# A change to a kernel

A Trainium2 kernel in Tile for eight cores. Each change is traced through the code before it is run; then its result is given, and at the end why.

## The inputs

From the reference program:

~~~python
kernel_name = 'mk_cond_seq_d2_seqx_r4_20015c'
~~~

The reference program's inputs, by name, type and shape, before any split over the cores:

~~~text
x: bfloat16 [8, 512, 288]
cond_1152: bfloat16 [8, 288]
L0_cond_P: bfloat16 [288, 64]
L0_cond_W: bfloat16 [2016, 288]
L0_cond_b: bfloat16 [2016]
L1_cond_w_adaln: bfloat16 [288, 1728]
L1_cond_b_adaln: bfloat16 [1728]
L1_cond_w_qkv: bfloat16 [288, 864]
L1_cond_b_qkv: bfloat16 [864]
L1_cond_w_proj: bfloat16 [288, 288]
L1_cond_b_proj: bfloat16 [288]
L1_cond_w_gate: bfloat16 [288, 4]
L1_cond_w1: bfloat16 [4, 288, 1152]
L1_cond_b1: bfloat16 [4, 1152]
L1_cond_w2: bfloat16 [4, 1152, 288]
L1_cond_b2: bfloat16 [4, 288]
~~~

## The kernel

This version passes the check below. Parts that the changes do not touch are left out, as marked.

~~~python
import numpy as np
from concourse import mybir
import concourse.bass as bass
F = mybir.dt.float32
BF = mybir.dt.bfloat16
H = mybir.dt.float16
I32 = mybir.dt.int32
A = mybir.AluOpType
AF = mybir.ActivationFunctionType
AX = mybir.AxisListType
PSUM = bass.MemoryType.PSUM
C8 = ("core_a", "core_b", "hbm")
NEWTON = 5
PRE = 3
# ... lines 15 to 29 left out
def kernel(tc, ins, outs):
    nc = tc.nc
    V, S, T, G, SY = nc.vector, nc.scalar, nc.tensor, nc.gpsimd, nc.sync
# ... lines 33 to 36 left out
    mm = T.matmul
    x_in, cond_in = ins["x"], ins["cond_1152"]
    vdram = nc.dram_tensor("vflat", [8, 252], F, kind="Internal")
    with tc.tile_pool(name="res", bufs=1) as res, tc.tile_pool(name="wk", bufs=2) as wk:
# ... lines 41 to 43 left out
        S.dma_start(out=cond_sb[:], in_=cond_in[:, :])
# ... lines 45 to 47 left out
        S.dma_start(out=W_sb[:], in_=ins["L0_cond_W"][:, :].rearrange("(t p) c -> p t c", p=126))
# ... lines 49 to 111 left out
        on = res.tile([128, 4, 288], H, name="on")
# ... lines 113 to 117 left out
        gmsa = res.tile([128, 288], F, name="gmsa")
        gmlp = res.tile([128, 288], F, name="gmlp")
# ... lines 120 to 164 left out
        with tc.tile_pool(name="p1", bufs=2) as p1, \
             tc.tile_pool(name="ps1", bufs=1, space=PSUM) as ps1:
# ... lines 167 to 170 left out
            def at(t, fn):
                plan.append((t, seq[0], fn))
                seq[0] += 1
# ... lines 174 to 182 left out
            def v_b():
                wt_ps = ps1.tile([96, 3, 256], BF, name="wt_ps", tag="mi")
# ... lines 185 to 189 left out
                S.copy(WT[:], wt_ps[:, :, 0:252])
                sct_ps = ps1.tile([96, 3, 8], H, name="sct_ps", tag="mi2")
# ... lines 192 to 196 left out
            def v_c():
                v_ps = ps1.tile([8, 252], F, name="v_ps", tag="mi")
# ... lines 199 to 202 left out
                S.copy(vs[:], v_ps[:])
# ... lines 204 to 222 left out
            at(10.5, p_early)
            at(11.0, v_a)
            at(11.2, v_b)
            at(14.0, v_c)
            at(15.9, v_d)
            at(38.0, p_late)
            def n_gram():
                g_ps = ps1.tile([64, 64], F, name="g_ps", tag="ch")
# ... lines 231 to 241 left out
            def n_pt():
                pt_ps = ps1.tile([64, 288], BF, name="pt_ps", tag="mi2")
                for c in range(3):
                    T.transpose(out=pt_ps[:, 96 * c:96 * c + 96], in_=P_sb[:, c, :], identity=identb[0:96, 0:96])
                PT = res.tile([64, 288], F, name="PT")
                S.copy(PT[:], pt_ps[:])
                R["PTh"] = p1.tile([64, 64], H, name="PTh", bufs=1)
                G.tensor_copy(R["PTh"][:], PT[:, 0:64])
                R["PT"] = PT
            def n_init():
# ... lines 252 to 254 left out
                gd_ps = ps1.tile([64, 64], F, name="gd_ps", tag="ch")
# ... lines 256 to 261 left out
            def n_h1():
                t_ps = ps1.tile([64, 64], F, name="t_ps", tag="ch")
# ... lines 264 to 266 left out
                m_ps = ps1.tile([64, 64], F, name="m_ps", tag="ch2")
                mm(m_ps[:], lhsT=idf, rhs=idm3, start=True, stop=False)
                R["T"], R["mps"] = T_sb, m_ps
            def n_h2(half=False):
                def f():
                    Cm, m_ps = R["C"], R["mps"]
                    mm(m_ps[:], lhsT=Cm[:], rhs=R["T"][:], start=False, stop=True)
                    x_ps = ps1.tile([64, 64], F, name="x_ps", tag="xp")
                    mm(x_ps[:], lhsT=Cm[:], rhs=R["X"][:], start=True, stop=True)
                    Cn = p1.tile([64, 64], F, name="Cn", tag="Cm", bufs=3)
                    V.tensor_tensor(out=Cn[:], in0=m_ps[:], in1=cmask, op=A.mult)
                    Mn = p1.tile([64, 64], F, name="Mn", tag="Msb", bufs=2)
                    S.copy(Mn[:], m_ps[:])
                    if half:
                        R["Xh"] = p1.tile([64, 64], H, name="Xh", bufs=1)
                        R["Ch"] = p1.tile([64, 64], H, name="Ch", bufs=1)
                        S.copy(R["Xh"][:], x_ps[:])
                        V.tensor_copy(R["Ch"][:], Cn[:])
                    Xn = p1.tile([64, 64], F, name="Xn", tag="X", bufs=3)
                    S.copy(Xn[:], x_ps[:])
                    R["X"], R["C"], R["M"] = Xn, Cn, Mn
                return f
            def w_early_a():
                xt_ps = ps1.tile([64, 64], F, name="waxt", tag="mi2")
                mm(xt_ps[:], lhsT=R["Xh"][:], rhs=R["Ch"][:], start=True, stop=True)
                R["XTh"] = p1.tile([64, 64], H, name="XTh", bufs=1)
                S.copy(R["XTh"][:], xt_ps[:])
            def w_early_b():
                w_ps = ps1.tile([64, 128], F, name="waw", tag="mi2")
                mm(w_ps[:, 0:64], lhsT=R["PTh"][:], rhs=R["XTh"][:], start=True, stop=True)
                mm(w_ps[:, 64:128], lhsT=R["XTh"][:], rhs=R["PTh"][:], start=True, stop=True)
                R["wah"] = p1.tile([64, 128], H, name="waWWh", bufs=1)
                S.copy(R["wah"][:], w_ps[:])
            def n_xt(nm):
                def f():
                    xt_ps = ps1.tile([64, 64], F, name=nm + "xt", tag="xp")
                    mm(xt_ps[:], lhsT=R["X"][:], rhs=R["C"][:], start=True, stop=True)
                    XT = p1.tile([64, 64], F, name=nm + "XT", bufs=1)
                    S.copy(XT[:], xt_ps[:])
                    R[nm] = XT
                return f
            def n_w(nm, full):
                def f():
                    XT, PT = R[nm], R["PT"]
                    w_ps = ps1.tile([64, 128], F, name=nm + "w", tag="xp")
                    mm(w_ps[:, 0:64], lhsT=PT[:, 0:64], rhs=XT[:], start=True, stop=True)
                    mm(w_ps[:, 64:128], lhsT=XT[:], rhs=PT[:, 0:64], start=True, stop=True)
                    WWh = p1.tile([64, 128], H, name=nm + "WWh", bufs=1)
                    S.copy(WWh[:], w_ps[:])
                    R[nm + "h"] = WWh
                    if full:
                        WW = p1.tile([64, 128], F, name="WW", bufs=1)
                        S.copy(WW[:], w_ps[:])
                        R["WW"] = WW
                return f
            at(13.5, n_gram)
            at(14.6, n_pt)
            at(15.3, n_init)
            def x_t(k):
                def f():
                    if k == 0:
                        R["xT"] = p1.tile([96, 3, 512], BF, name="xT", bufs=1)
                    xt = ps1.tile([96, 512], BF, name="xt", tag="mi")
                    for c in range(4):
                        T.transpose(out=xt[:, 128 * c:128 * c + 128], in_=x_sb[:, c, 96 * k:96 * k + 96], identity=identb[:])
                    S.copy(R["xT"][:, k, :], xt[:])
                return f
            HS = 0.95
            t = 16.3
            for it in range(NEWTON - 1):
                if it == 2:
                    at(t - 0.1, w_early_a)
                    at(t + 0.45, w_early_b)
                at(t, n_h1)
                at(t + HS, n_h2(it == 1))
                if it < 3:
                    at(t + HS + 0.05, x_t(it))
                t += 2 * HS
            def n_check():
                d_ = p1.tile([64, 64], F, name="mchk", bufs=1)
                G.tensor_tensor(out=d_[:], in0=R["M"][:], in1=idm3, op=A.subtract)
                G.tensor_tensor(out=d_[:], in0=d_[:], in1=idf, op=A.subtract)
                G.tensor_tensor(out=d_[:], in0=d_[:], in1=d_[:], op=A.mult)
                R["mchk"] = d_
            def n_check2():
                mx_ = p1.tile([64, 1], F, name="mchx", bufs=1)
                V.tensor_reduce(out=mx_[:], in_=R["mchk"][:], axis=AX.X, op=A.add)
# ... lines 354 to 365 stand in the diff
                else:
                    mm(s_ps[:], lhsT=identh[0:64, 0:64], rhs=R[key][:], start=True, stop=False)
                state["s_ps"] = s_ps
            def sweep(key, lowout, last=False, ahead=None):
                def f():
                    if not state:
                        src = R[key]
                    else:
                        if "s_ps" not in state:
                            start_w(key)
                        s_ps = state.pop("s_ps")
                        Ln, Un = state["L"], state["U"]
                        mm(s_ps[:, 0:64], lhsT=Ln[:], rhs=Un[:], start=False, stop=False)
                        mm(s_ps[:, 64:128], lhsT=Un[:], rhs=Ln[:], start=False, stop=True)
                        if ahead:
                            start_w(ahead)
                        src = s_ps
                    v_ = p1.tile([64, 1], F, name="v_", tag="v_", bufs=3)
                    jk = p1.tile([64, 64], F, name="junk2", tag="junk")
                    V.tensor_tensor_reduce(out=jk[:], in0=src[:, 0:64], in1=idf, op0=A.mult, op1=A.add,
                                           scale=0.5, scalar=-0.5, accum_out=v_[:])
                    state["vp"], state["v"] = state.get("v"), v_
                    if last:
                        return
                    dt = H if lowout else F
                    Un = p1.tile([64, 64], dt, name="Un", tag="Un" + str(lowout))
                    V.tensor_tensor(out=Un[:], in0=src[:, 0:64], in1=mU, op=A.mult)
                    hp = p1.tile([64, 1], F, name="hp", tag="hp")
                    V.tensor_scalar(out=hp[:], in0=v_[:], scalar1=-0.5, scalar2=v_[:, 0:1], op0=A.is_ge, op1=A.add)
                    rr = p1.tile([64, 1], F, name="rr", tag="rr")
                    V.reciprocal(rr[:], hp[:])
                    Ln = p1.tile([64, 64], dt, name="Ln", tag="Ln" + str(lowout))
# ... lines 398 to 407 stand in the diff
                ts += SWEEP
            for i in range(N32):
                at(ts, sweep("WW", False, last=(i == N32 - 1), ahead="WW" if i < N32 - 1 else None))
                ts += SWEEP + 0.6
            t_s = ts
            def e_a():
                Au = R["Au"]
                Am = p1.tile([64, 64], F, name="Am", bufs=1)
                stt(Am[:], Au[:], 0.5 / (1 << SQ), mU, op1=A.mult)
                G.tensor_copy(w1_sb[0:1, 0, :, 0:1], Au[0:1, 1:5].rearrange("p (e o) -> p e o", o=1))
                G.tensor_copy(w1r[:, 0, 0:1], zcol[:])
                G.tensor_copy(w2_sb[0:1, 0:36:9, 0:1], Au[0:1, 1:5].rearrange("p (e o) -> p e o", o=1))
                for e in range(4):
                    SY.dma_start(out=w1_sb[:, :, e, :], in_=ins["L1_cond_w1"][e, 0:256].rearrange("(k p) n -> p k n", p=128))
                for r in range(3):
                    SY.dma_start(out=w1r[32 * r:32 * r + 32, :, :], in_=ins["L1_cond_w1"][:, 256:288, :].rearrange("e p n -> p e n"))
                for e in range(4):
                    SY.dma_start(out=w2_sb[:, 9 * e:9 * e + 9, :], in_=ins["L1_cond_w2"][e].rearrange("(m p) n -> p m n", p=128))
                at_ps = ps1.tile([64, 64], F, name="at_ps", tag="ex")
                T.transpose(out=at_ps[:], in_=Am[:], identity=idf)
                B = p1.tile([64, 64], F, name="B", bufs=1)
                nB = p1.tile([64, 64], F, name="nB", bufs=1)
                V.tensor_tensor(out=B[:], in0=Am[:], in1=at_ps[:], op=A.subtract)
                V.tensor_tensor(out=nB[:], in0=at_ps[:], in1=Am[:], op=A.subtract)
                R["B"], R["nB"] = B, nB
            def e_b():
                B, nB = R["B"], R["nB"]
                B2 = p1.tile([64, 64], F, name="B2", bufs=1)
                e_ps = ps1.tile([64, 128], F, name="e_ps0", tag="ex")
                mm(e_ps[:, 0:64], lhsT=nB[:], rhs=B[:], start=True, stop=True)
                S.copy(B2[:], e_ps[:, 0:64])
                R["B2"] = B2
            def e_c():
                B, B2 = R["B"], R["B2"]
                e_ps = ps1.tile([64, 128], F, name="e_ps1", tag="ex")
                mm(e_ps[:, 0:64], lhsT=B2[:], rhs=B[:], start=True, stop=True)
                mm(e_ps[:, 64:128], lhsT=B2[:], rhs=B2[:], start=True, stop=True)
                B34 = p1.tile([64, 128], F, name="B34", bufs=1)
                S.copy(B34[:], e_ps[:])
                q1 = p1.tile([64, 64], F, name="q1", bufs=1)
                e0 = p1.tile([64, 64], F, name="e0", bufs=1)
                o0 = p1.tile([64, 64], F, name="o0", bufs=1)
                LL = p1.tile([64, 128], F, name="LL", bufs=1)
                B3 = B34[:, 0:64]
                B2q = p1.tile([64, 64], F, name="B2q", bufs=1)
                B2e = p1.tile([64, 64], F, name="B2e", bufs=1)
                B3o = p1.tile([64, 64], F, name="B3o", bufs=1)
                S.activation(B2q[:], B2[:], AF.Copy, scale=1.0 / 720)
                S.activation(B2e[:], B2[:], AF.Copy, scale=0.5)
                S.activation(B3o[:], B3, AF.Copy, scale=1.0 / 6)
                G.tensor_tensor(out=q1[:], in0=B2q[:], in1=id24, op=A.add)
                G.tensor_tensor(out=e0[:], in0=B2e[:], in1=idf, op=A.add)
                G.tensor_tensor(out=o0[:], in0=B3o[:], in1=B[:], op=A.add)
                G.tensor_tensor(out=LL[:, 0:64], in0=e0[:], in1=o0[:], op=A.add)
                G.tensor_tensor(out=LL[:, 64:128], in0=e0[:], in1=o0[:], op=A.subtract)
                R["B34"], R["q1"], R["LL"] = B34, q1, LL
            def e_d1():
                B, B34, q1 = R["B"], R["B34"], R["q1"]
                B3, B4 = B34[:, 0:64], B34[:, 64:128]
                qe = p1.tile([64, 64], F, name="qe", bufs=1)
                qo = p1.tile([64, 64], F, name="qo", bufs=1)
                QQ = p1.tile([64, 128], F, name="QQ", bufs=1)
                stt(qo[:], B3, 120.0 / 5040, B[:])
                stt(qe[:], B4, 1.0 / 40320, q1[:])
                stt(QQ[:, 0:64], qo[:], 1.0 / 120, qe[:])
                stt(QQ[:, 64:128], qo[:], -1.0 / 120, qe[:])
                R["QQ"] = QQ
            def e_d2():
                e_ps = ps1.tile([64, 128], F, name="e_ps2", tag="ex")
                mm(e_ps[:], lhsT=R["B34"][:, 64:128], rhs=R["QQ"][:], start=True, stop=True)
                RR = p1.tile([64, 128], F, name="RR", tag="RR")
                V.tensor_tensor(out=RR[:], in0=e_ps[:], in1=R["LL"][:], op=A.add)
                R["RR"] = RR
            def e_q(last):
                def f():
                    RR = R["RR"]
                    e_ps = ps1.tile([64, 128], F, name="e_ps3", tag="ex")
                    if not last:
                        mm(e_ps[:, 0:64], lhsT=RR[:, 64:128], rhs=RR[:, 0:64], start=True, stop=True)
                    mm(e_ps[:, 64:128], lhsT=RR[:, 0:64], rhs=RR[:, 64:128], start=True, stop=True)
                    if last:
                        FT = res.tile([64, 64], F, name="FT")
                        V.tensor_tensor(out=FT[:], in0=e_ps[:, 64:128], in1=idf, op=A.subtract)
                        R["FT"] = FT
                    else:
                        RRn = p1.tile([64, 128], F, name="RRn", tag="RR")
# ... lines 494 to 505 stand in the diff
            def a_so():
                sO = p1.tile([96, 3], H, name="sO", bufs=1)
                S.activation(sO[:].unsqueeze(2), R["scT"][:, :, bass.ds(pid, 1)], AF.Copy, scale=0.5)
                sOb = p1.tile([96, 3, 128], H, name="sOb", bufs=1)
                S.copy(sOb[:], sO[:].unsqueeze(2).to_broadcast([96, 3, 128]))
                R["sO"], R["sOb"] = sO, sOb
            def a_bt():
                bc_ps = ps1.tile([128, 8], BF, name="bc_ps", tag="mi2")
                T.transpose(out=bc_ps[:, 0:4], in_=bq_r[:].rearrange("g j d -> g (j d)"), identity=identb[0:4, 0:4])
                T.transpose(out=bc_ps[:, 4:8], in_=bk_r[:].rearrange("g j d -> g (j d)"), identity=identb[0:4, 0:4])
                S.activation(bcol[:, 0:4], bc_ps[:, 0:4], AF.Copy, scale=hd)
                S.copy(bcol[:, 4:8], bc_ps[:, 4:8])
            def a_b1():
                b1_ps = ps1.tile([128, 36], BF, name="b1_ps", tag="mi2")
                T.transpose(out=b1_ps[:], in_=b1_r[:], identity=identb[0:36, 0:36])
                S.copy(b1c[:], b1_ps[:])
            def a_bv():
                bv_ps = ps1.tile([96, 4], F, name="bv_ps", tag="mi2")
                for k in range(3):
                    mm(bv_ps[:, k:k + 1], lhsT=bv_1[0:1, 96 * k:96 * k + 96], rhs=ones1[0:1, 0:1], start=True, stop=True)
                bvT = p1.tile([96, 3], H, name="bvT", bufs=1)
                S.copy(bvT[:], bv_ps[:, 0:3])
                R["bvT"] = bvT
            def a_bv2():
                bw_ps = ps1.tile([1, 288], F, name="bw_ps", tag="sw")
                for k in range(3):
                    mm(bw_ps[:], lhsT=R["bvT"][:, k:k + 1], rhs=wproj[:, k, :], start=(k == 0), stop=False)
                mm(bw_ps[:], lhsT=ones1[0:1, 0:1], rhs=bp_1[:], start=False, stop=True)
                R["bw"] = p1.tile([1, 288], F, name="bw", bufs=1)
                S.copy(R["bw"][:], bw_ps[:])
            def a_mc(vi, m):
                def f():
                    if "mc" not in R:
                        R["mc"] = ps1.tile([128, 12], F, name="mc_ps", tag="mc")
                    v6 = (0, 1, 3, 4)[vi]
                    ci = 3 * vi + m
                    outs_ = []
                    if vi < 2:
                        outs_ = [(0, 96, 288 * v6 + 96 * m)]
                    elif m < 2:
                        outs_ = [(0, 128, 288 * v6 + 128 * m)]
                    else:
                        outs_ = [(32 * r, 32, 288 * v6 + 256) for r in range(3)]
                    for p0, n, col in outs_:
                        for k in range(3):
                            mm(R["mc"][p0:p0 + n, ci:ci + 1], lhsT=wada[:, k, col:col + n], rhs=R["sO"][:, k:k + 1],
                               start=(k == 0), stop=False)
                        mm(R["mc"][p0:p0 + n, ci:ci + 1], lhsT=bada_1[0:1, col:col + n], rhs=ones1[0:1, 0:1],
                           start=False, stop=True)
                return f
            def mods(stage):
                mc = R.get("mc")
                if stage == 0:
                    for vi in range(2):
                        for m in range(3):
                            a_mc(vi, m)()
                    mc = R["mc"]
                    S.copy(modc[0:96, 0:3], mc[0:96, 0:3])
                    S.activation(modc[0:96, 3:6], mc[0:96, 3:6], AF.Identity, bias=ones_f[0:96, 0:1])
                else:
                    del R["mc"]
                    for vi in range(2, 4):
                        for m in range(3):
                            a_mc(vi, m)()
                    mc = R["mc"]
                    S.copy(modc[:, 6:8], mc[:, 6:8])
                    S.copy(modc[0:96, 8:9], mc[0:96, 8:9])
                    S.activation(modc[:, 9:11], mc[:, 9:11], AF.Identity, bias=ones_f[:, 0:1])
                    S.activation(modc[0:96, 11:12], mc[0:96, 11:12], AF.Identity, bias=ones_f[0:96, 0:1])
            def a_g(v6, gt, k):
                def f():
                    if k == 0:
                        R["gp"] = ps1.tile([128, 288], F, name="gp", tag="mc")
                    gp = R["gp"]
                    if k < 3:
                        mm(gp[:], lhsT=R["sOb"][:, k, :], rhs=wada[:, k, 288 * v6:288 * v6 + 288], start=(k == 0), stop=False)
                    else:
                        mm(gp[:], lhsT=ones1[0:1, :], rhs=bada_1[0:1, 288 * v6:288 * v6 + 288], start=False, stop=True)
                        S.copy(gt[:], gp[:])
# ... lines 585 to 596 stand in the diff
                        R["yps"] = ps1.tile([64, 512], F, name="y_ps", tag="ch")
                    mm(R["yps"][:], lhsT=P_sb[:, k, :], rhs=R["xT"][:, k, :], start=(k == 0), stop=(k == 2))
                    if k == 2:
                        R["Y0"] = res.tile([64, 512], H, name="Y0")
                        S.copy(R["Y0"][:], R["yps"][:])
                return f
            def x_z():
                X5b = p1.tile([64, 64], H, name="X5b", bufs=1)
                S.copy(X5b[:], R["wb"][:])
                z_ps = ps1.tile([64, 512], F, name="z_ps", tag="mi2")
                mm(z_ps[:], lhsT=X5b[:], rhs=R["Y0"][:], start=True, stop=True)
# ... lines 608 to 623 stand in the diff
                    mm(r_ps[:], lhsT=identb[:], rhs=x_sb[:, c, :], start=True, stop=False)
# ... lines 625 to 638 stand in the diff
                V.tensor_scalar(out=FV[:], in0=fv_ps[:], scalar1=sg[:, 0:1], scalar2=None, op0=A.mult)
                for c in range(4):
                    mm(R["rps"][c][:], lhsT=R["zT"][:, 128 * c:128 * c + 128], rhs=FV[:], start=False, stop=True)
                    S.copy(x_rot[:, c, :], R["rps"][c][:])
                a_bv2()
                layernorm1(p1, ps1, ("xp", "ex"), mods)
                a_wpb()
                n_check2()
                dv = p1.tile([64, 2], F, name="dv", bufs=1)
                V.tensor_tensor(out=dv[:, 0:1], in0=state["v"][:], in1=state["vp"][:], op=A.subtract)
                V.tensor_scalar(out=dv[:, 1:2], in0=state["v"][:], scalar1=0.5, scalar2=None, op0=A.add)
                V.tensor_tensor(out=dv[:], in0=dv[:], in1=dv[:], op=A.mult)
                V.tensor_scalar(out=dv[:, 0:1], in0=dv[:, 0:1], scalar1=9.0, scalar2=1e-13, op0=A.mult, op1=A.add)
                V.tensor_tensor(out=okq[:, 1:2], in0=dv[:, 1:2], in1=dv[:, 0:1], op=A.is_gt)
            def a_wp():
                for k in range(3):
# ... lines 655 to 662 stand in the diff
                for _, _, fn in sorted(plan, key=lambda p: (p[0], p[1])):
                    fn()
        fr_pool.__exit__(None, None, None)
        def exact_rotation(pf, psf):
            big = 1e15
            Wm = pf.tile([64, 128], F, name="Wm")
            Uf = pf.tile([64, 64], F, name="Uf")
            Lf = pf.tile([64, 64], F, name="Lf")
            tm = pf.tile([64, 64], F, name="tm")
            vf = pf.tile([64, 1], F, name="vf")
            hf = pf.tile([64, 1], F, name="hf")
            rf = pf.tile([64, 1], F, name="rf")
            def clamp(out, in_):
                V.tensor_scalar(out=out, in0=in_, scalar1=big, scalar2=-big, op0=A.min, op1=A.max)
            def sweeps(shift):
                V.memset(Uf[:], 0.0)
                V.memset(Lf[:], 0.0)
                with tc.For_i(0, 66, 1):
                    s_ps = psf.tile([64, 128], F, name="sf")
                    mm(s_ps[:], lhsT=idf, rhs=Wm[:], start=True, stop=False)
                    mm(s_ps[:, 0:64], lhsT=Lf[:], rhs=Uf[:], start=False, stop=False)
                    mm(s_ps[:, 64:128], lhsT=Uf[:], rhs=Lf[:], start=False, stop=True)
                    V.tensor_tensor_reduce(out=tm[:], in0=s_ps[:, 0:64], in1=idf, op0=A.mult, op1=A.add,
                                           scale=0.5, scalar=(-0.5 if shift else 0.0), accum_out=vf[:])
                    if shift:
                        V.tensor_scalar(out=hf[:], in0=vf[:], scalar1=-0.5, scalar2=vf[:, 0:1], op0=A.is_ge, op1=A.add)
                    else:
                        V.tensor_copy(hf[:], vf[:])
                    V.reciprocal(rf[:], hf[:])
                    clamp(rf[:], rf[:])
                    clamp(Uf[:], s_ps[:, 0:64])
                    V.tensor_tensor(out=Uf[:], in0=Uf[:], in1=mU, op=A.mult)
                    V.tensor_scalar(out=Lf[:], in0=s_ps[:, 64:128], scalar1=rf[:, 0:1], scalar2=None, op0=A.mult)
                    clamp(Lf[:], Lf[:])
                    V.tensor_tensor(out=Lf[:], in0=Lf[:], in1=mL, op=A.mult)
            V.tensor_copy(Wm[:, 0:64], R["G"][:])
            V.tensor_copy(Wm[:, 64:128], R["G"][:])
            sweeps(False)
            dsf = pf.tile([64, 1], F, name="dsf")
            V.tensor_scalar(out=dsf[:], in0=vf[:], scalar1=2.0, scalar2=None, op0=A.mult)
            G.tensor_tensor(out=dsf[:], in0=dsf[:], in1=nhalf[0:64, 0:1], op=A.pow)
            def product(lhsT, rhs, out):
                q_ps = psf.tile([64, 64], F, name="qf", bufs=2)
                mm(q_ps[:], lhsT=lhsT, rhs=rhs, start=True, stop=True)
                V.tensor_copy(out, q_ps[:])
            Y = pf.tile([64, 64], F, name="Yf")
            V.tensor_tensor(out=Y[:], in0=Lf[:], in1=idf, op=A.add)
            K, KT = Lf, pf.tile([64, 64], F, name="KT0")
            product(Lf[:], idf, KT[:])
            for n in range(5):
                K2 = pf.tile([64, 64], F, name=f"K{n}")
                KT2 = pf.tile([64, 64], F, name=f"KT{n + 1}")
                product(KT[:], K[:], K2[:])
                product(K[:], KT[:], KT2[:])
                K, KT = K2, KT2
                t_ps = psf.tile([64, 64], F, name="qf", bufs=2)
                mm(t_ps[:], lhsT=KT[:], rhs=Y[:], start=True, stop=True)
                V.tensor_tensor(out=Y[:], in0=t_ps[:], in1=Y[:], op=A.add)
            Xf = pf.tile([64, 64], F, name="Xf")
            XT = pf.tile([64, 64], F, name="XTf")
            product(Y[:], idf, Xf[:])
            V.tensor_scalar(out=Xf[:], in0=Xf[:], scalar1=dsf[:, 0:1], scalar2=None, op0=A.mult)
            product(Xf[:], idf, XT[:])
            product(R["PT"][:, 0:64], XT[:], Wm[:, 0:64])
            product(XT[:], R["PT"][:, 0:64], Wm[:, 64:128])
            sweeps(True)
            sg = pf.tile([64, 1], F, name="sgf")
            V.tensor_scalar(out=sg[:], in0=vf[:], scalar1=-0.5, scalar2=-2.0, op0=A.is_ge, op1=A.mult)
            V.tensor_scalar(out=sg[:], in0=sg[:], scalar1=1.0, scalar2=None, op0=A.add)
            XTh = pf.tile([64, 64], H, name="XTh")
            V.tensor_copy(XTh[:], XT[:])
            z_ps = psf.tile([64, 512], F, name="zf")
            mm(z_ps[:], lhsT=XTh[:], rhs=R["Y0"][:], start=True, stop=True)
            zT = pf.tile([64, 512], H, name="zTf")
            V.tensor_copy(zT[:], z_ps[:])
            u_ps = psf.tile([64, 288], F, name="uf")
            mm(u_ps[:], lhsT=XT[:], rhs=R["PT"][:], start=True, stop=True)
            UT = pf.tile([64, 288], H, name="UTf")
            V.tensor_copy(UT[:], u_ps[:])
            FTs = pf.tile([64, 64], H, name="FTsf")
            V.tensor_scalar(out=FTs[:], in0=R["FT"][:], scalar1=sg[:, 0:1], scalar2=None, op0=A.mult)
            fv_ps = psf.tile([64, 288], F, name="uf")
            mm(fv_ps[:], lhsT=FTs[:], rhs=UT[:], start=True, stop=True)
# ... lines 746 to 758 left out
        def q_proj(g, h, psp, tag, bufs, on_act=False):
# ... lines 760 to 878 left out
        def moe(h, psp, units, hooks={}):
# ... lines 880 to 892 left out
            def w2(e, c):
# ... lines 894 to 901 left out
                if e == 2:
                    V.tensor_tensor(out=a_, in0=a_, in1=gmlp[:], op=A.mult)
                    V.tensor_tensor(out=a_, in0=a_, in1=x1[:, cc_, :], op=A.add)
                if e == 3:
                    V.scalar_tensor_tensor(out=last[c][:], in0=ep, scalar=cw[:, cc_, 3:4], in1=gmlp[:], op0=A.mult, op1=A.mult)
# ... lines 907 to 914 left out
        with tc.tile_pool(name="ps3", bufs=1, space=PSUM) as ps3, tc.tile_pool(name="p3", bufs=1) as p3, \
# ... lines 916 to 997 left out
        with tc.tile_pool(name="ps5", bufs=1, space=PSUM) as ps5, tc.tile_pool(name="p5", bufs=1) as p5, \
# ... lines 999 to 1014 left out
        with tc.tile_pool(name="ps6", bufs=1, space=PSUM) as ps6:
# ... lines 1016 to 1019 left out
        with tc.If(bad > 0):
            with tc.tile_pool(name="pf", bufs=1) as pf:
                with tc.tile_pool(name="psf", bufs=1, space=PSUM) as psf:
                    exact_rotation(pf, psf)
                with tc.tile_pool(name="psg", bufs=1, space=PSUM) as psg:
# ... lines 1025 to 1065 left out
                with tc.tile_pool(name="psh", bufs=1, space=PSUM) as psh:
# ... lines 1067 to 1079 left out
~~~

## The check

Each version is built for the chip and then run in the instruction-level simulator with its race detector on. The run must end, and the outputs must be finite and agree with the reference within bounds. A version can fail by a data race, a semaphore race, a deadlock, NaN or inf, wrong values, a read of memory that it has not written, or a refusal by the build. The simulator fills memory that was never written with NaN and refuses most reads of bytes that still belong to an earlier tile. Tile gives a tile its slot at its first write; tiles of one tag take their slots in the order in which the code first writes them, while other ready work may be reordered; a deadlock over slots is found when the kernel is built.

## Change 1, to the kernel above

~~~diff
--- before.py
+++ after.py
@@ -354,12 +354,12 @@
                 V.tensor_scalar(out=okq[:, 0:1], in0=mx_[:], scalar1=3e-5, scalar2=None, op0=A.is_le)
             at(t + 0.6, n_check)
             at(t, n_xt("wb"))
-            at(t + 0.7, n_w("wb", True))
+            at(24.2, n_w("wb", True))
             t_w = 25.9
             state = {}
             def start_w(key):
                 state["n"] = state.get("n", 0) + 1
-                tag = "sw" if state["n"] % 2 else ("ex" if key == "wah" else "xp")
+                tag = "sw" if state["n"] % 2 else ("ch2" if key == "wah" else "xp")
                 s_ps = ps1.tile([64, 128], F, name="s_ps", tag=tag)
                 if key == "WW":
                     mm(s_ps[:], lhsT=idf, rhs=R["WW"][:], start=True, stop=False)
@@ -398,10 +398,9 @@
                     V.scalar_tensor_tensor(out=Ln[:], in0=src[:, 64:128], scalar=rr[:, 0:1], in1=mL, op0=A.mult, op1=A.mult)
                     state["L"], state["U"] = Ln, Un
                 return f
-            ts = 21.1
             for i in range(PRE):
-                at(ts, sweep("wah", True, ahead="wah" if 0 < i < PRE - 1 else None))
-                ts += 1.6
+                at((21.1, 22.98, 24.3)[i], sweep("wah", True, ahead="wah" if 0 < i < PRE - 1 else None))
+            ts = 25.9
             ts = max(ts, t_w)
             for i in range(N16):
                 at(ts, sweep("wbh", i < N16 - 1, ahead="wbh" if i < N16 - 1 else "WW"))
@@ -494,12 +493,12 @@
                         S.copy(RRn[:], e_ps[:])
                         R["RR"] = RRn
                 return f
-            at(24.4, e_a)
-            at(25.0, e_b)
-            at(26.0, e_c)
-            at(27.55, e_d1)
-            at(29.15, e_d2)
-            te = 29.9
+            at(22.96, e_a)
+            at(24.25, e_b)
+            at(24.4, e_c)
+            at(25.95, e_d1)
+            at(27.52, e_d2)
+            te = 29.12
             for q in range(SQ):
                 at(te, e_q(q == SQ - 1))
                 te += SWEEP
@@ -585,12 +584,12 @@
                 return f
             at(14.9, a_so)
             tg = 0.0
-            for v6, gt, ts_ in ((2, gmsa, (17.0, 18.9, 20.8, 21.5)), (5, gmlp, (22.5, 25.6, 27.0, 28.6))):
+            for v6, gt, ts_ in ((2, gmsa, (17.0, 18.9, 20.8, 21.5)), (5, gmlp, (24.45, 29.16, 32.36, 35.56))):
                 for k in range(4):
                     at(ts_[k], a_g(v6, gt, k))
-            at(24.6, a_bt)
-            at(25.5, a_b1)
-            at(26.2, a_bv)
+            at(24.42, a_bt)
+            at(25.99, a_b1)
+            at(29.2, a_bv)
             def x_y(k):
                 def f():
                     if k == 0:
@@ -608,16 +607,19 @@
                 zT = p1.tile([64, 512], H, name="zT", bufs=1)
                 S.copy(zT[:], z_ps[:])
                 R["zT"] = zT
-            def x_u():
-                ut_ps = ps1.tile([64, 288], F, name="ut_ps", tag="mi2")
-                mm(ut_ps[:], lhsT=R["wb"][:], rhs=R["PT"][:], start=True, stop=True)
-                UT = p1.tile([64, 288], H, name="UT", bufs=1)
-                S.copy(UT[:], ut_ps[:])
-                R["UT"] = UT
+            def x_u(hh):
+                def f():
+                    if hh == 0:
+                        R["UT"] = p1.tile([64, 288], H, name="UT", bufs=1)
+                    ut_ps = ps1.tile([64, 144], F, name="ut_ps", tag="ch2")
+                    mm(ut_ps[:], lhsT=R["wb"][:], rhs=R["PT"][:, 144 * hh:144 * hh + 144], start=True, stop=True)
+                    S.copy(R["UT"][:, 144 * hh:144 * hh + 144], ut_ps[:])
+                return f
             for k in range(3):
-                at((26.9, 28.5, 30.1)[k], x_y(k))
-            at(31.7, x_z)
-            at(33.3, x_u)
+                at((27.54, 30.76, 33.96)[k], x_y(k))
+            at(37.2, x_z)
+            at(25.96, x_u(0))
+            at(27.6, x_u(1))
             def x_pre(c):
                 def f():
                     r_ps = ps1.tile([128, 288], F, name="r_ps", tag=("ch", "ch2", "mi", "mi2")[c])
@@ -625,14 +627,14 @@
                     R.setdefault("rps", []).append(r_ps)
                 return f
             def x_rotate():
+                for c in range(1, 4):
+                    x_pre(c)()
                 sg0 = p1.tile([64, 1], F, name="sg0", bufs=1)
                 sg = p1.tile([64, 1], F, name="sg", bufs=1)
                 V.tensor_scalar(out=sg0[:], in0=state["v"][:], scalar1=-0.5, scalar2=-2.0, op0=A.is_ge, op1=A.mult)
                 FTs = p1.tile([64, 64], H, name="FTs", bufs=1)
                 stt(FTs[:], R["FT"][:], sg0[:, 0:1], R["FT"][:])
                 V.tensor_scalar(out=sg[:], in0=sg0[:], scalar1=1.0, scalar2=None, op0=A.add)
-                x_pre(2)()
-                x_pre(3)()
                 fv_ps = ps1.tile([64, 288], F, name="fv_ps", tag="sw")
                 mm(fv_ps[:], lhsT=FTs[:], rhs=R["UT"][:], start=True, stop=True)
                 FV = p1.tile([64, 288], H, name="FV", bufs=1)
@@ -655,8 +657,7 @@
                     G.tensor_tensor(out=wpg[:, k, :], in0=wproj[:, k, :], in1=gmsa[0:96, :], op=A.mult)
             def a_wpb():
                 G.tensor_tensor(out=bpg[:], in0=R["bw"][:], in1=gmsa[0:1, :], op=A.mult)
-            at(34.9, x_pre(0))
-            at(36.5, x_pre(1))
+            at(37.3, x_pre(0))
             at(max(t_s, te) + 0.2, x_rotate)
             at(37.0, a_wp)
             with tc.manual_schedule(engines={ET.PE, ET.Activation, ET.DVE, ET.Pool}):
~~~

### Trace

1. Hunks in diff order.
 - Hunk 1: `n_w("wb", True)` moves from t + 0.7 to 24.2. The second `wah` sweep tile moves from PSUM tag `ex` to `ch2`.
 - Hunk 2: the three `wah` sweeps go to 21.1, 22.98 and 24.3, and `ts` restarts at 25.9.
 - Hunk 3: `e_a` to `e_d2` and `te` move earlier (tag `ex`, tiles Am, B, B2, B34, QQ).
 - Hunk 4: the `gmlp` steps of `a_g` (tag `mc`) and `a_bt`, `a_b1`, `a_bv` (tag `mi2`) move.
 - Hunk 5: `x_u` is split into two [64, 144] halves on tag `ch2`; `x_y` (tag `ch`), `x_z` (tag `mi2`) and `x_u` move.
 - Hunk 6: `x_rotate` calls `x_pre(1..3)` at its head.
 - Hunk 7: only `x_pre(0)` stays in the plan, at 37.3.

2. Order of the plan. `sorted(plan, ...)` calls the functions by time under `manual_schedule` for PE, Activation, DVE and Pool. The Newton loop has t = 16.3, 18.2, 20.1, 22.0. So `n_h1` runs at 16.3, 18.2, 20.1, 22.0 and `n_h2` at 17.25, 19.15, 21.05, 22.95. `w_early_a` is at 20.0, `w_early_b` at 20.55, and `x_t` at 17.3, 19.2, 21.1. After the loop t = 23.9: `n_xt` 23.9, `n_w` 24.2, `n_check` 24.5. The merged new order from there is: `n_h2` 22.95, `e_a` 22.96, sweep 22.98, `n_xt` 23.9, `n_w` 24.2, `e_b` 24.25, sweep 24.3, `e_c` 24.4, `a_bt` 24.42, `a_g` 24.45, `n_check` 24.5, sweep 25.9, `e_d1` 25.95, `x_u(0)` 25.96, `a_b1` 25.99.

3. Does the Newton product still hold `ch2` when a sweep takes it? `n_h1` at 22.0 makes the last `m_ps`. Its readers, `V.tensor_tensor(out=Cn[:], in0=m_ps[:]...)` and `S.copy(Mn[:], m_ps[:])`, are in `n_h2` at 22.95. Sweep 0 at 21.1 has an empty `state`, so it reads `R["wah"]` and takes no PSUM. Sweep 1 at 22.98 calls `start_w("wah")` with n = 1 (tag `sw`), then the ahead call with n = 2 (tag `ch2`). All reads of `m_ps` are already issued, 0.03 earlier in plan time, far more than float rounding. The slot wait points backwards, so no cycle forms.

4. When is that `ch2` tile released? Sweep 2 at 24.3 pops it, adds two products, and reads `src` through V for the diagonal, Un and Ln. Its `ahead` is None. The next `ch2` tile is `x_u(0)` at 25.96, read by `S.copy(R["UT"][:, 144 * hh:...], ut_ps[:])`; then `x_u(1)` at 27.6; then `x_pre(1)` in `x_rotate`. Each first write follows all reads of its predecessor. The chain closes.

5. Sweep parity after that. At 25.9 `"s_ps" not in state` holds, so n = 3 takes `sw`, last read by sweep 1. Its ahead tile, n = 4, takes `xp`, whose previous tile is `w_ps` of `n_w`, copied twice by S at 24.2. Later sweeps alternate `sw` and `xp`: the tag of the ahead tile was last read one sweep earlier. `R["wbh"]` and `R["WW"]` are set at 24.2, before 25.9. No stale tile is met.

6. Is `e_a` at 22.96 too early for `R["Au"]`? The code that sets it is left out. In the old order `e_a` ran at 24.4. The plan entries between 22.96 and 24.4 in the old order are sweeps, the `n_xt` step and part of `a_g`, all printed, and none assigns `R["Au"]`. Whoever assigns it therefore already runs before 22.96. The other inputs `mU`, `zcol` and `idf` are constants not made in the moved functions.

7. Tag `ex` now serves `at_ps` (22.96), `e_ps0` (24.25), `e_ps1` (24.4), `e_ps2` (27.52), `e_ps3` (29.12 on), then `layernorm1`. Each is read in the same function that makes it: V for `at_ps`, S for `e_ps0` and `e_ps1`, V for `e_ps2`, and S or V for `e_ps3`. B2 is written at 24.25 and read at 24.4. `R["QQ"]` at 25.95 precedes 27.52, and `R["RR"]` precedes `e_q`. FT is written by the last `e_q`, at te − SWEEP, before `x_rotate` at `max(t_s, te) + 0.2`. `e_ps1` is fp32 [64, 128], two finished groups in one bank; by the Trainium skill's PSUM page a later first matmul clears bits and not data, so the first half survives.

8. Long accumulations. `gp` for `gmlp` opens at 24.45 and is added to at 29.16, 32.36 and 35.56. Does anything else enter bank `mc`? The `gmsa` group ended at 21.5 with its S copy, and `mc_ps` is made in `mods`, called from `layernorm1` inside `x_rotate`. `y_ps` on tag `ch` is open from 27.54 to 33.96; the last earlier `ch` tile is `t_ps` at 22.0, and the next is `x_pre(0)` at 37.3. On the PSUM page of the Trainium skill, a second group's first matmul clears the bits of its own bank and quadrants only; no second group shares these banks.

9. Tag `mi2`: `waw` 20.55, `bc_ps` 24.42, `b1_ps` 25.99, `bv_ps` 29.2, `z_ps` 37.2, `x_pre(3)` in `x_rotate`. All but the last are copied out by S in their own function. `R["bvT"]` exists before `a_bv2`. Tag `mi` is free since `xt` at 21.1, so `x_pre(2)` takes it freely.

10. The split of `x_u`. Both halves use `R["wb"]` (23.9) and `R["PT"]` (14.6), both fp32 with 64 partitions; columns 0 to 143 and 144 to 287 cover UT fully. `x_u(0)` at 25.96 creates `R["UT"]` before `x_u(1)`. The matmul `rhs=R["UT"][:]` in `x_rotate` reads bytes all written. Each element is the same sum as before. SBUF does not grow.

11. `x_rotate` needs `zT` (37.2) and `rps[0]` (37.3) made first, or the list order breaks. `N16`, `N32`, `SWEEP` and `SQ` are left out. The passing order needed `x_rotate` after 36.5, since `x_pre(1)` sat there, so that order alone does not prove a time past 37.3. The moved steps sit just past 25.9, 27.5, 29.1, 32.3 and 35.5, a grid of about 1.6 per sweep, which suggests further sweeps near or past 37.1. The exact time cannot be formed; nothing printed shows it below 37.3.

12. Inside `x_rotate`, `x_pre(1)`, `(2)`, `(3)` append in order, so `rps[1..3]` match c = 1..3. They take `ch2`, `mi` and `mi2`; `fv_ps` takes `sw`, whose last reader is an earlier sweep. The four residual groups stay open in four distinct banks until `stop=True`, and the S copies follow.

13. Weighing. Every retagged tile and every moved read is preceded by its producer, and all slot releases point backwards in the issue order. The arithmetic is unchanged. The riskiest new access is the `ch2` tile in sweep 1, closed by `S.copy(Mn[:], m_ps[:])` in `n_h2` at 22.95. The leftover risk is the unseen time of `x_rotate`. The forecast is a pass.

Verdict before the run: it passes the check (chance of passing: 88 in 100).

### Result

The version passed the check.

## Why change 1 passed

A near version deadlocked:

~~~text
concourse.bass_interp.DeadlockException: Deadlock detected!
Tile e_ps0_421 (needed by I-422, InstMatmult from kernel.py::436) is waiting for a slot of tag 'ex' of pool 'ps1' (bufs=1); all of that tag's slots are held by s_ps_396.
If the tiles on a line above must be live at the same time, raise bufs= for their tag or give some of them another tag.
Core 0, ins I-423, InstTensorCopy from kernel.py::437 deadlocked waiting for instruction I-422, InstMatmult from kernel.py::436 to complete in instruction I-423
Core 0, ins I-424, InstMatmult from kernel.py::378 deadlocked waiting for instruction I-422, InstMatmult from kernel.py::436 to start in instruction I-424
[cut]
~~~

From that version to this one:

~~~diff
--- before.py
+++ after.py
@@ -360,5 +360,5 @@
             def start_w(key):
                 state["n"] = state.get("n", 0) + 1
-                tag = "sw" if state["n"] % 2 else ("ex" if key == "wah" else "xp")
+                tag = "sw" if state["n"] % 2 else ("ch2" if key == "wah" else "xp")
                 s_ps = ps1.tile([64, 128], F, name="s_ps", tag=tag)
                 if key == "WW":
~~~

The easiest place to break is the second `wah` sweep tile. It is first written by `start_w(ahead)` in the sweep at 22.98 and last read in the sweep at 24.3, and the change puts `at(24.25, e_b)` between those two. `e_b` needs a tile of tag `ex`, whose pool is `bufs=1`.

The near version kept that sweep tile on `ex`. Its message says `e_ps0_421`, needed by I-422, waits for `ex`, "held by s_ps_396". I-424, likely `mm(s_ps[:, 0:64], lhsT=Ln[:], ...)` of the 24.3 sweep, waits for I-422 to start, because `manual_schedule` keeps PE in plan order. The reads that would release `s_ps_396` therefore come after I-424, which closes the cycle.

`tag = "sw" if state["n"] % 2 else ("ch2" if key == "wah" else "xp")` removes it: `ex` then holds only `at_ps` (22.96, read in `e_a`) before `e_ps0`. On `ch2`, the last `m_ps` is read by V and S in `n_h2` at 22.95, before 22.98, and the next user, `x_u(0)`, comes at 25.96, after the 24.3 reads.

In the earlier kernel the same tag was safe because `at(24.4, e_a)` came after the sweep at 24.3. The deciding rule, from the message and the check's slot text, is that a one-slot tile must be released by work that does not depend on the next tile's first write, or on work behind that write in an engine's fixed order.

On a chip. No chip run of this version is shown, and a pass in the simulator leaves that open.

The trace in hindsight. The forecast was right. Steps 3, 4 and 7 decided it together: `ch2` is free at 22.98 and again by 25.96, and every remaining `ex` tile is read in its own function. The trace did not spell out that `e_b` at 24.25 falls between the two sweeps that write and read the tile, which is what the near version's message shows.

Step 6 is false in "sweeps, the n_xt step and part of a_g": in the old order, between 22.96 and 24.4 stand one sweep (24.3) and `n_xt` (23.9); the `a_g` steps were at 22.5 and 25.6. Its conclusion on `R["Au"]` rested on left-out lines, and step 11's time for `x_rotate` on a guess about the left-out `SWEEP` and counts. The pass settles both doubts for the simulator.

To carry over. When steps are re-timed under a manual schedule, list for each one-slot PSUM tag every tile's first write and last read in plan order, including tiles started ahead, and check that no other tile of that tag is first written in between.
